# A change to a kernel

A Trainium2 kernel in raw Bass. Each change is traced through the code before it is run; then its result is given, and at the end why.

## The inputs

From the reference program:

~~~python
kernel_name = 'mk_xattn_ffn_d2_seqx_r4_5e1875'
~~~

The reference program's inputs, by name, type and shape:

~~~text
x: float32 [4, 512, 256]
ctx_1024: float32 [4, 512, 256]
L0_xattn_Wq: float32 [256, 16]
L0_xattn_bq: float32 [16]
L0_xattn_Wk: float32 [256, 16]
L0_xattn_bk: float32 [16]
L0_xattn_Wv: float32 [256, 16]
L0_xattn_bv: float32 [16]
L0_xattn_Wc: float32 [256, 256]
L0_xattn_bc: float32 [256]
L0_xattn_Wo: float32 [256, 256]
L0_xattn_bo: float32 [256]
L0_ffn_gate_w: float32 [8, 256]
L0_ffn_w_up: float32 [8, 512, 256]
L0_ffn_w_down: float32 [8, 256, 512]
L0_ffn_expert_bias: float32 [8]
L1_xattn_Wq: float32 [256, 256]
L1_xattn_bq: float32 [256]
L1_xattn_Wk: float32 [256, 256]
L1_xattn_bk: float32 [256]
L1_xattn_Wv: float32 [256, 256]
L1_xattn_bv: float32 [256]
L1_xattn_Wo: float32 [256, 256]
L1_xattn_bo: float32 [256]
L1_ffn_Wg: float32 [256, 12]
L1_ffn_Wup: float32 [12, 256, 1024]
L1_ffn_bup: float32 [12, 1024]
L1_ffn_Wdown: float32 [12, 1024, 256]
L1_ffn_bdown: float32 [12, 256]
~~~

## The kernel

This version passes the check below. Parts that the changes do not touch are left out, as marked.

~~~python
from contextlib import ExitStack
import numpy as np
# ... lines 3 to 8 stand in the diff
ALU = mybir.AluOpType
ACT = mybir.ActivationFunctionType
AX = mybir.AxisListType
P = 128
B, S, D = 4, 512, 256
NT = B * S // P
TB = S // P
KC = D // P
NH = 16
DH = D // NH
HG = 4
SLOTW = 32
EPS = 1e-5
BT = 256
E0, K0, H0 = 8, 2, 512
E1, K1, H1 = 12, 3, 1024
NB0 = (B * S * K0 // BT + E0 - 1 + 1) // 2 * 2
NB1 = (B * S * K1 // BT + E1 - 1 + 1) // 2 * 2
C_ID, C_TRI, C_ONE, C_CAUSAL, C_HEAD, C_FOLD, C_IE, C_IB, C_SEL, C_END = np.cumsum(
# ... lines 28 to 41 left out
class Chain:
    def __init__(self, engine, sem):
        self.engine, self.sem, self.base, self.turn, self.per, self.n = engine, sem, 0, 0, 0, 0
    def enter(self, turn, per):
        self.base, self.turn, self.per, self.n = self.base + self.n, turn, per, 0
    def leave(self, turns):
        assert self.n == self.per, (self.n, self.per)
        self.base, self.turn, self.per, self.n = self.base + turns * self.per, 0, 0, 0
    def link(self, ins):
        self.n += 1
        ins.then_inc(self.sem, 1)
        self.engine.wait_ge(self.sem, self.turn * self.per + (self.base + self.n))
STOP = 9
def build(nc, A, out):
    with ExitStack() as ctx:
        def sb(name, shape, dt=F32):
            return ctx.enter_context(nc.sbuf_tensor(name, shape, dt))
        def sem(name):
            return ctx.enter_context(nc.semaphore(name))
        bank = [ctx.enter_context(nc.psum_tensor(f"bank{i}", [P, 512], F32)) for i in range(8)]
        sorted_x = nc.dram_tensor("sorted_x", (NB1 * BT, D), F32, kind="Internal").ap()
        sorted_y = nc.dram_tensor("sorted_y", (NB1 * BT, D), F32, kind="Internal").ap()
        con = sb("con", [P, C_END])
        ident = con[:, C_ID:C_TRI]
        before = con[:, C_TRI:C_ONE]
# ... lines 67 to 79 left out
        weff = sb("weff", [DH + 1, D])
        gw0 = sb("gw0", [P, KC, E0])
        eb0 = sb("eb0", [P, E0])
        wq1, wk1, wv1, wo1 = (sb(n, [P, KC, D]) for n in ("wq1", "wk1", "wv1", "wo1"))
        bq1, bk1 = sb("bq1", [P, KC]), sb("bk1", [P, KC])
        bv1, bo1 = sb("bv1", [P, D]), sb("bo1", [P, D])
# ... lines 86 to 94 stand in the diff
        rstd = sb("rstd", [P, TB])
# ... lines 96 to 127 stand in the diff
        idx8 = sb("idx8", [P, NT, 8], U32)
        idxf = sb("idxf", [P, NT, 8])
        hot = [sb(f"hot{k}", [P, NT, E1]) for k in range(K1)]
        sel = sb("sel", [P, NT, E1])
        slot = sb("slot", [P, NT, E1])
        runs = sb("runs", [P, NT + 1, E1])
        work = sb("work", [P, NT, E1])
        wtop = sb("wtop", [P, K1, NT])
        wsum = sb("wsum", [P, NT])
        slotf = sb("slotf", [P, K1, NT])
        sloti = sb("sloti", [P, K1, NT], I32)
        nblk = sb("nblk", [P, E1])
        nblki = sb("nblki", [P, E1], I32)
        upto = sb("upto", [P, E1])
# ... lines 142 to 150 stand in the diff
        setup_done = sem("setup_done")
        dve_turn, sp_turn = sem("dve_turn"), sem("sp_turn")
        zeroed = sem("zeroed")
        fold_psum, fold_ready = sem("fold_psum"), sem("fold_ready")
        var_ready, std_ready, xn_ready = sem("var_ready"), sem("std_ready"), sem("xn_ready")
        xt_psum, xnT_ready = sem("xt_psum"), sem("xnT_ready")
# ... lines 157 to 170 left out
        route = []
        moe = []
        for i in range(2):
            route.append({n: sem(f"{n}_{i}") for n in (
# ... lines 175 to 181 stand in the diff
        out_v = out.rearrange("b (t p) d -> p (b t) d", p=P)
        def row(ap, n, parts=P):
            return ap.rearrange("(a n) -> a n", a=1).broadcast_to((parts, n)) if parts > 1 else ap.rearrange("(a n) -> a n", a=1)
        loads = [
            (con[:, :], A["con"]),
# ... lines 187 to 210 left out
        LAYERS = [dict(E=E0, K=K0, H=H0, NB=NB0, up=A["up0"], dn=A["dn0"]),
                  dict(E=E1, K=K1, H=H1, NB=NB1, up=A["up1"], dn=A["L1_ffn_Wdown"])]
        @block.sync
        def _(sp):
            for dst, src in loads:
                sp.dma_start(dst, src).then_inc(weights_in, 16)
            def ctx_load(b, layer):
                sp.dma_start(ctxT[:, :, :], A["ctxT"].rearrange("(c p) n -> p c n", p=P)[:, :, bass.ts(b, S)]).then_inc(ctx_in, 16)
            ctx_load(0, 0)
            with sp.Fori(1, B) as b:
                sp.wait_ge(v_ready, b)
                sp.sem_inc(sp_turn, 1)
                sp.wait_ge(qk_ready, 2 * b)
                sp.sem_inc(sp_turn, 1)
# ... lines 225 to 259 stand in the diff
                store(NB - 1, 1)
            if STOP >= 2:
                expert_loads(0)
            if STOP >= 3:
                sp.wait_ge(route[0]["combined"], 1)
                ctx_load(0, 1)
                with sp.Fori(1, B) as b:
                    sp.wait_ge(k1_ready, 2 * b)
                    sp.sem_inc(sp_turn, 1)
                    sp.wait_ge(v1_ready, 2 * b)
                    sp.sem_inc(sp_turn, 1)
# ... lines 271 to 274 left out
        def _(pe):
# ... lines 276 to 335 left out
            def ranks(i):
                L, R = LAYERS[i], route[i]
                pe.wait_ge(R["sel_ready"], 1)
                n = NT * L["E"]
                s = sel[:, :, :].rearrange("p t e -> p (t e)")[:, 0:n]
                pe.matmul(bank[0][:, 0:n], before, s, start=True, stop=True)
# ... lines 342 to 387 stand in the diff
            if STOP >= 3:
                pe.nop().then_inc(pt1_psum, 6)
                pe.nop().then_inc(ot_psum, 2)
                with pe.Fori(0, B) as b:
                    pe.wait_ge(ctx_in, b * 16 + 16 * (B + 1))
# ... lines 393 to 483 left out
        def _(act):
# ... lines 485 to 492 left out
            with act.Fori(0, B) as b:
# ... lines 494 to 499 left out
                for q in range(TB):
                    act.wait_ge(negmax0, 4 * b + q + 1)
                    act.activation(p0[:, q, :], bank[q][:, :], ACT.Exp, bias=negmax[:, 0, q:q + 1],
                                   accum_out=rowsum[:, q:q + 1]).then_inc(probs0, 1)
                act.wait_ge(pt0_psum, b + 1)
                for k in range(2):
                    act.activation(pT0[:, k, :], bank[4 + k][:, :], ACT.Copy).then_inc(pt0_act, 1)
                act.wait_ge(o0_psum, b + 1)
                act.activation(oT0, bank[0][0:DH + 1, :], ACT.Copy).then_inc(o0_ready, 1)
                ln_std(2 * b + 1)
                ln_turned(2 * b + 1, 6)
            def gates(i):
                R = route[i]
                if i == 0:
                    act.wait_ge(logits_ready, B)
                    n = NT * E0
                    act.activation(keys[:, :, :].rearrange("p t e -> p (t e)")[:, 0:n],
                                   logits[:, :, :].rearrange("p t e -> p (t e)")[:, 0:n], ACT.Sigmoid).then_inc(R["exp_ready"], 1)
                else:
                    act.wait_ge(R["exp_in"], 1)
# ... lines 520 to 548 stand in the diff
            if STOP >= 3:
                act.nop().then_inc(probs1, 3)
                act.nop().then_inc(pt1_act, 2)
                act.nop().then_inc(ot_taken, 1)
                with act.Fori(0, B) as b:
                    for c in range(KC):
                        act.wait_ge(kv1_psum, 4 * b + (c + 1))
                        act.activation(kT1[:, c, :], bank[5 + c][:, :], ACT.Identity, bias=bk1[:, c:c + 1]).then_inc(k1_ready, 1)
# ... lines 557 to 563 left out
                    def exps(h):
                        act.wait_ge(pt1_psum, b * (3 * NH) + (3 * h + 3))
                        for part, tiles in enumerate(((3,), (2,), (1, 0))):
                            act.wait_ge(negmax1, b * (3 * NH) + (3 * h + part + 1))
                            at = 0
                            for q in tiles:
                                w = (q + 1) * P
                                last = act.activation(p1[:, h % 2, QOFF[q]:QOFF[q] + w], bank[part][:, at:at + w], ACT.Exp,
                                                      bias=negmax[:, h % 2, q:q + 1])
# ... lines 573 to 604 left out
        def _(pool):
# ... lines 606 to 610 left out
            def scatter(i):
                L, R = LAYERS[i], route[i]
# ... lines 613 to 615 left out
                for k in range(L["K"]):
                    for t in range(NT):
                        src = xw[k][:, t, :] if i == 0 else xn[:, t, :]
                        pool.indirect_dma_start(sorted_x, bass.IndirectOffsetOnAxis(sloti[:, k, t:t + 1].bitcast(U32), 0),
                                                src, None).then_inc(R["scattered"], 16)
            def gather(i):
                L, R = LAYERS[i], route[i]
                pool.wait_ge(moe[i]["store_even"], 16 * (L["NB"] // 2 + 1))
                pool.wait_ge(moe[i]["store_odd"], 16 * (L["NB"] // 2 + 1))
                for t in range(NT):
                    if t >= 4:
                        pool.wait_ge(R["combined"], t - 3)
                    for k in range(L["K"]):
                        pool.indirect_dma_start(gat[:, t % 4, k, :], None, sorted_y[0:L["NB"] * BT, :],
                                                bass.IndirectOffsetOnAxis(sloti[:, k, t:t + 1].bitcast(U32), 0)).then_inc(R[f"gathered{t % 4}"], 16)
            if STOP >= 2:
                scatter(0)
                gather(0)
            if STOP >= 4:
                scatter(1)
# ... lines 636 to 653 stand in the diff
                last.then_inc(xn_ready, 1)
            dve.memset(eps[:, :], EPS)
            dve.memset(zeros[:, :], 0.0)
            dve.memset(v0[:, :, DH:DH + 1], 1.0)
# ... lines 658 to 660 left out
            dve.tensor_scalar(bq1[:, :], bq1[:, :], 0.25, None, ALU.mult)
            dve.tensor_scalar(bq0[:, :], bq0[:, :], 0.25, None, ALU.mult).then_inc(setup_done, 1)
            dve.wait_ge(fold_psum, 1)
            dve.tensor_copy(wcT[:, 0, 0:DH], bank[0][:, 0:DH])
            dve.tensor_copy(wcT[:, 1, 0:DH], bank[1][:, 0:DH]).then_inc(fold_ready, 1)
# ... lines 666 to 672 stand in the diff
                dve.wait_ge(kv_psum, 2 * b + 2)
                dve.tensor_tensor(v0[:, :, 0:DH], bank[2][:, 0:TB * DH].rearrange("p (k d) -> p k d", k=TB),
                                  bv0[:, :].unsqueeze(1).broadcast_to((P, TB, DH)), ALU.add).then_inc(v_ready, 1)
                for q in range(TB):
                    dve.wait_ge(scores0, 4 * b + q + 1)
                    dve.tensor_reduce(negmax[:, 0, q:q + 1], bank[q][:, :], AX.X, ALU.max, negate=True).then_inc(negmax0, 1)
                dve.wait_ge(pt0_psum, b + 1)
# ... lines 680 to 697 stand in the diff
                E, K, NB = L["E"], L["K"], L["NB"]
                def view(t):
                    return t[:, :, :].rearrange("p t e -> p (t e)")[:, 0:NT * E].rearrange("p (t e) -> p t e", t=NT)
                lg, ky, se, sl, wk = (view(t) for t in (logits, keys, sel, slot, work))
# ... lines 702 to 727 stand in the diff
                    for k in range(K):
# ... lines 729 to 785 stand in the diff
                K = L["K"]
                for t in range(NT):
                    dve.wait_ge(R[f"gathered{t % 4}"], 16 * K * (t // 4 + 1))
                    for k in range(K):
                        g = gat[:, t % 4, k, :]
                        if i == 0:
                            last = dve.tensor_tensor(x[:, t, :], x[:, t, :], g, ALU.add)
# ... lines 793 to 799 stand in the diff
                router(0)
                experts(0)
                combine(0)
            if STOP >= 3:
                dve.memset(v1[:, :, :, :], 0.0).then_inc(v1_cleared, 1)
                dve.wait_ge(v1_cleared, 1)
                dve.memset(v1[:, :, :, DH:DH + 1], 1.0)
# ... lines 807 to 813 stand in the diff
                    for k in range(2):
                        dve.wait_ge(kv1_psum, 4 * b + (3 + k))
                        for j in range(2):
                            last = dve.tensor_tensor(v1[:, 2 * k + j, :, 0:DH],
                                                     bank[k][:, j * D:(j + 1) * D].rearrange("p (h d) -> p h d", h=NH),
# ... lines 819 to 821 left out
                    for h in range(NH):
                        dve.tensor_scalar(kz[:, h, :], kT1[:, h // 8, :], headmask[:, h % 8:h % 8 + 1], None, ALU.mult).then_inc(kz_ready, 1)
                    def maxima(h):
                        for part, tiles in enumerate(((3,), (2,), (1, 0))):
                            dve.wait_ge(scores1, b * (3 * NH) + (3 * h + part + 1))
# ... lines 827 to 832 left out
                    def take_probs(h):
                        s = (h // HG % 2) * HG + h % HG
                        dve.wait_ge(ot_psum, b * 4 + (h // HG + 1))
                        dve.wait_ge(pt1_psum, b * (3 * NH) + (3 * h + 7))
                        dve.tensor_copy(pT1[:, s, 0:512], bank[3][:, :]).then_inc(pt1_dve, 1)
# ... lines 838 to 844 stand in the diff
                    maxima(0)
                    for h in range(NH):
                        if h < NH - 1:
                            maxima(h + 1)
                        take_probs(h)
                        if h % HG == 1 and h > 1:
                            normalise(h // HG - 1)
                    normalise(3)
                    for q in range(TB):
# ... lines 854 to 868 stand in the diff
                combine(1)
            dve.nop().then_inc(out_done, 1)
STEPS_ATTN0 = 7
STEPS_ATTN1 = 11
# ... lines 873 to 893 left out
~~~

## The check

Each version is built for the chip and then run in the instruction-level simulator with its race detector on. The run must end, and the outputs must be finite and agree with the reference within bounds. A version can fail by a data race, a semaphore race, a deadlock, NaN or inf, wrong values, a read of memory that it has not written, or a refusal by the build. The simulator fills memory that was never written with NaN and refuses most reads of bytes that still belong to an earlier tile.

## Change 1, to the kernel above

~~~diff
--- before.py
+++ after.py
@@ -3,6 +3,7 @@
 import concourse.bass as bass
 from concourse import mybir
 F32 = mybir.dt.float32
+F32R = mybir.dt.float32r
 BF16 = mybir.dt.bfloat16
 I32 = mybir.dt.int32
 U32 = mybir.dt.uint32
@@ -86,9 +87,6 @@
         gw1 = sb("gw1", [P, KC, E1])
         x = sb("x", [P, NT, D])
         xn = sb("xn", [P, NT, D])
-        ctxT = sb("ctxT", [P, KC, S])
-        xnb = sb("xnb", [P, TB, D])
-        xnT = sb("xnT", [P, KC, S])
         stats = sb("stats", [P, TB, 6])
         mv = sb("mv", [P, TB, 2])
         std = sb("std", [P, TB])
@@ -96,32 +94,6 @@
         negmax = sb("negmax", [P, 2, TB])
         rowsum = sb("rowsum", [P, TB])
         rinv = sb("rinv", [P, TB])
-        regA = sb("regA", [P, 16 * S])
-        regB = sb("regB", [P, 10 * 1024 + 256 * 0])
-        qT0, kT0 = regA[0:DH, 0:512], regA[0:DH, 512:1024]
-        v0 = regA[:, 1024:1024 + TB * 17].rearrange("p (k d) -> p k d", k=TB)
-        p0 = regA[:, 2048:4096].rearrange("p (q k) -> p q k", q=TB)
-        pT0 = regA[:, 4096:6144].rearrange("p (k q) -> p k q", k=TB)
-        oT0 = regA[0:DH + 1, 6144:6656]
-        kz = regA[:, :].rearrange("p (h k) -> p h k", h=NH)
-        PW = S * (TB + 1) // 2
-        pT1 = regB[:, 0:8 * PW].rearrange("p (s w) -> p s w", s=8)
-        p1 = sb("p1", [P, 2, PW])
-        qT1, kT1 = sb("qT1", [P, KC, S]), sb("kT1", [P, KC, S])
-        v1 = sb("v1", [P, TB, NH, SLOTW])
-        oTs = sb("oTs", [P, S])
-        o1 = sb("o1", [P, TB, D])
-        oT1 = sb("oT1", [P, KC, S])
-        orec = sb("orec", [P, TB, HG])
-        wup = [regB[:, i * 4096:i * 4096 + 2048] for i in range(2)]
-        wdn = [regB[:, i * 4096 + 2048:i * 4096 + 4096] for i in range(2)]
-        hid = [regA[:, i * 2048:(i + 1) * 2048] for i in range(2)]
-        relu = [regA[:, 4096 + i * 512:4096 + (i + 1) * 512] for i in range(2)]
-        xsc = [p1[:, :, :].rearrange("p a w -> p (a w)")[:, i * 512:(i + 1) * 512] for i in range(2)]
-        xT = [p1[:, :, :].rearrange("p a w -> p (a w)")[:, 1024 + i * 512:1024 + (i + 1) * 512] for i in range(2)]
-        ysb = [oT1[:, i, :] for i in range(2)]
-        bup = [sb(f"bup{i}", [P, H1 // P]) for i in range(2)]
-        bdn = [sb(f"bdn{i}", [P, D]) for i in range(2)]
         logits = sb("logits", [P, NT, E1])
         keys = sb("keys", [P, NT, E1])
         top8 = sb("top8", [P, NT, 8])
@@ -142,9 +114,44 @@
         past = sb("past", [1, NB1, E1])
         owner = sb("owner", [1, NB1])
         owneri = sb("owneri", [1, NB1], I32)
-        xw = [regA[:, 0:4096].rearrange("p (t d) -> p t d", t=NT),
-              regA[:, 4096:8192].rearrange("p (t d) -> p t d", t=NT)]
-        gat = regB[:, 0:4 * K1 * D].rearrange("p (r k d) -> p r k d", r=4, k=K1)
+        with ExitStack() as scope:
+            def ab(name, shape, dt=F32):
+                return scope.enter_context(nc.sbuf_tensor(name, shape, dt))
+            regA = ab("regA", [P, 16 * S])
+            kz = regA[:, :].rearrange("p (h k) -> p h k", h=NH)
+            qT0, kT0 = regA[0:DH, 0:512], regA[0:DH, 512:1024]
+            v0 = regA[:, 1024:1024 + TB * 17].rearrange("p (k d) -> p k d", k=TB)
+            p0 = regA[:, 2048:4096].rearrange("p (q k) -> p q k", q=TB)
+            pT0 = regA[:, 4096:6144].rearrange("p (k q) -> p k q", k=TB)
+            oT0 = regA[0:DH + 1, 6144:6656]
+            xw = [regA[:, 0:4096].rearrange("p (t d) -> p t d", t=NT),
+                  regA[:, 4096:8192].rearrange("p (t d) -> p t d", t=NT)]
+            PW = S * (TB + 1) // 2
+            pT1 = ab("pT1", [P, 8, PW])
+            gat = pT1[:, :, :].rearrange("p s w -> p (s w)")[:, 0:4 * K1 * D].rearrange("p (r k d) -> p r k d", r=4, k=K1)
+            p1 = ab("p1", [P, 2, PW])
+            qT1, kT1 = ab("qT1", [P, KC, S]), ab("kT1", [P, KC, S])
+            v1 = ab("v1", [P, TB, NH, SLOTW])
+            oTs = ab("oTs", [P, S])
+            o1 = ab("o1", [P, TB, D])
+            oT1 = ab("oT1", [P, KC, S])
+            orec = ab("orec", [P, TB, HG])
+            ctxT = ab("ctxT", [P, KC, S])
+            xnb = ab("xnb", [P, TB, D])
+            xnT = ab("xnT", [P, KC, S])
+        with ExitStack() as scope:
+            def mb(name, shape, dt=F32):
+                return scope.enter_context(nc.sbuf_tensor(name, shape, dt))
+            xT = [mb(f"xT{i}", [P, 2, 512], F32R) for i in range(2)]
+            hid = [mb(f"hid{i}", [P, 2, 2048], F32R) for i in range(2)]
+            hraw = [mb(f"hraw{i}", [P, 512]) for i in range(2)]
+            xsc = [mb(f"xsc{i}", [P, 512]) for i in range(2)]
+            ysb = [mb(f"ysb{i}", [P, 512]) for i in range(2)]
+            bup = [mb(f"bup{i}", [P, H1 // P]) for i in range(2)]
+            bdn = [mb(f"bdn{i}", [P, D]) for i in range(2)]
+            wraw = [mb("wraw_up", [P, 2048]), mb("wraw_down", [P, 2048])]
+            wup = [mb(f"wup{i}", [P, 2, 2048], F32R) for i in range(2)]
+            wdn = [mb(f"wdn{i}", [P, 2, 2048], F32R) for i in range(2)]
         weights_in = sem("weights_in")
         ctx_in = sem("ctx_in")
         dve_step = sem("dve_step")
@@ -175,7 +182,9 @@
                 "gate_ready", "sel_ready", "rank_psum", "slots_ready", "owner_ready", "scattered",
                 "exp_in", "exp_ready", "gathered0", "gathered1", "gathered2", "gathered3", "combined")})
             moe.append({n: sem(f"{n}_{i}") for n in (
-                "load_even", "load_odd", "xt_psum", "xT_ready", "up_psum", "h_ready", "relu_ready", "y_psum",
+                "up_in", "down_in", "x_even", "x_odd", "bias_even", "bias_odd", "dbias_even", "dbias_odd",
+                "xt_psum", "x_high", "xT_ready", "up_high", "up_ready", "down_high", "down_ready",
+                "up_psum", "relu_ready", "h_raw", "h_ready", "y_psum",
                 "y_ready", "store_even", "store_odd")})
         block = ctx.enter_context(nc.Block())
         x_in = A["x"].rearrange("b (t p) d -> p (b t) d", p=P)
@@ -225,35 +234,63 @@
                 ctx_load(b, 0)
             def expert_loads(i):
                 L, M, R = LAYERS[i], moe[i], route[i]
-                ht = L["H"] // P
-                sp.wait_ge(R["owner_ready"], 1)
-                sp.wait_ge(R["scattered"], 16 * NT * L["K"])
-                def load(j, turn, par):
-                    sp.wait_ge(M["y_ready"], j + 1)
+                HT, NB = L["H"] // P, L["NB"]
+                CH = HT // 2
+                NW = KC * L["H"]
+                def hold(s, value):
+                    sp.wait_ge(s, value)
                     sp.sem_inc(sp_turn, 1)
-                    e = sp.value_load(owneri[0:1, bass.ds(j, 1)], min_val=0, max_val=L["E"] - 1)
-                    s = M["load_odd" if par else "load_even"]
-                    sp.dma_start(xsc[par].rearrange("p (i d) -> p i d", i=2),
-                                 sorted_x[bass.ts(j, BT), :].rearrange("(i p) d -> p i d", p=P)).then_inc(s, 16)
-                    sp.dma_start(wup[par][:, 0:KC * L["H"]].rearrange("p (c n) -> p c n", c=KC),
-                                 L["up"][bass.ds(e, 1)].rearrange("a (c p) n -> p (a c) n", p=P)).then_inc(s, 16)
-                    sp.dma_start(wdn[par][:, 0:ht * D].rearrange("p (c n) -> p c n", c=ht),
-                                 L["dn"][bass.ds(e, 1)].rearrange("a (c p) n -> p (a c) n", p=P)).then_inc(s, 16)
+                def expert(j):
+                    return sp.value_load(owneri[0:1, bass.ds(j, 1)], min_val=0, max_val=L["E"] - 1)
+                def load_up(j, par):
+                    first = isinstance(j, int)
+                    e = expert(j)
+                    if not first or j >= 1:
+                        hold(M["up_ready"], 2 * j)
+                    sp.dma_start(wraw[0][:, 0:NW].rearrange("p (c n) -> p c n", c=KC),
+                                 L["up"][bass.ds(e, 1)].rearrange("a (c p) n -> p (a c) n", p=P)).then_inc(M["up_in"], 16)
+                    if first and j == 0:
+                        sp.wait_ge(R["scattered"], 16 * NT * L["K"])
+                    if not first or j >= 2:
+                        hold(M["xt_psum"], j + (-1))
+                    sp.dma_start(xsc[par][:, :].rearrange("p (i d) -> p i d", i=2),
+                                 sorted_x[bass.ts(j, BT), :].rearrange("(i p) d -> p i d", p=P)).then_inc(M[("x_even", "x_odd")[par]], 16)
                     if i == 1:
-                        sp.dma_start(bup[par][:, :], A["bup1T"][bass.ds(e, 1)].rearrange("a p n -> p (a n)")).then_inc(s, 16)
-                        sp.dma_start(bdn[par][:, :], A["L1_ffn_bdown"][bass.ds(e, 1)].broadcast_to((P, D))).then_inc(s, 16)
+                        hold(M["h_raw"], j * CH if (not first or j) else CH)
+                        sp.dma_start(bup[par][:, :], A["bup1T"][bass.ds(e, 1)].rearrange("a p n -> p (a n)")).then_inc(M[("bias_even", "bias_odd")[par]], 16)
+                def load_down(j, par):
+                    e = expert(j)
+                    if not isinstance(j, int) or j >= 1:
+                        hold(M["down_ready"], 2 * j)
+                    sp.dma_start(wraw[1][:, 0:NW].rearrange("p (c n) -> p c n", c=HT),
+                                 L["dn"][bass.ds(e, 1)].rearrange("a (c p) n -> p (a c) n", p=P)).then_inc(M["down_in"], 16)
+                    return e
+                def load_bias(j, par, e):
+                    hold(M["y_ready"], j + 1)
+                    if i == 1:
+                        sp.dma_start(bdn[par][:, :], A["L1_ffn_bdown"][bass.ds(e, 1)].broadcast_to((P, D))).then_inc(M[("dbias_even", "dbias_odd")[par]], 16)
                 def store(j, par):
                     sp.dma_start(sorted_y[bass.ts(j, BT), :].rearrange("(i p) d -> p i d", p=P),
-                                 ysb[par].rearrange("p (i d) -> p i d", i=2)).then_inc(M["store_odd" if par else "store_even"], 16)
-                NB = L["NB"]
+                                 ysb[par][:, :].rearrange("p (i d) -> p i d", i=2)).then_inc(M[("store_even", "store_odd")[par]], 16)
                 sp.sem_inc(M["store_even"], 16)
                 sp.sem_inc(M["store_odd"], 16)
-                load(0, 0, 0)
-                load(1, 0, 1)
-                with sp.Fori(1, NB // 2) as t:
-                    for par in range(2):
-                        load(2 * t + par, t, par)
-                        store(2 * t + (par - 2), par)
+                sp.wait_ge(R["owner_ready"], 1)
+                load_up(0, 0)
+                load_bias(0, 0, load_down(0, 0))
+                load_up(1, 1)
+                load_bias(1, 1, load_down(1, 1))
+                load_up(2, 0)
+                def step(s, par, last=False):
+                    e = load_down(s + 2, par)
+                    if not last:
+                        load_up(s + 3, 1 - par)
+                    load_bias(s + 2, par, e)
+                    store(s, par)
+                with sp.Fori(0, (NB - 4) // 2) as t:
+                    step(2 * t, 0)
+                    step(2 * t + 1, 1)
+                step(NB - 4, 0)
+                step(NB - 3, 1, last=True)
                 sp.wait_ge(M["y_ready"], NB + 1)
                 store(NB - 2, 0)
                 sp.wait_ge(M["y_ready"], NB + 2)
@@ -342,46 +379,58 @@
                 pe.matmul(bank[1][:, 0:n], ones, s, start=True, stop=True).then_inc(R["rank_psum"], 1)
             def experts(i):
                 L, M, R = LAYERS[i], moe[i], route[i]
-                HT = L["H"] // P
+                HT, NB = L["H"] // P, L["NB"]
                 CH = HT // 2
-                NB = L["NB"]
+                PARTS = ((0, 0), (0, 1), (1, 0))
                 pe.nop().then_inc(M["y_psum"], 2)
+                pe.nop().then_inc(M["up_psum"], 2 * CH)
                 pe.wait_ge(R["slots_ready"], 1)
-                def up(j, turn, par):
-                    pe.wait_ge(M["load_odd" if par else "load_even"], (turn + 1) * (16 * (5 if i else 3)))
+                def turn(j, n, par):
+                    pe.wait_ge(M[("x_even", "x_odd")[par]], n * 16 + 16)
                     for c in range(KC):
                         for t in range(2):
                             last = pe.transpose(bank[0][:, c * BT + t * P:c * BT + (t + 1) * P],
                                                 xsc[par][:, t * D + c * P:t * D + (c + 1) * P], ident)
                     last.then_inc(M["xt_psum"], 1)
+                def up(j, par):
                     pe.wait_ge(M["xT_ready"], j + 1)
+                    pe.wait_ge(M["up_ready"], 2 * j + 2)
                     for ch in range(CH):
-                        pe.wait_ge(M["h_ready"], j * CH + (ch + 1))
+                        pe.wait_ge(M["h_raw"], j * CH + (ch + 1))
                         for m in range(2):
                             h = 2 * ch + m
                             for c in range(KC):
-                                last = pe.matmul(bank[1 + ch][:, m * BT:(m + 1) * BT],
-                                                 wup[par][:, c * L["H"] + h * P:c * L["H"] + (h + 1) * P],
-                                                 xT[par][:, c * BT:(c + 1) * BT], start=(c == 0), stop=(c == KC - 1))
+                                for w, v in PARTS:
+                                    last = pe.matmul(bank[1 + ch][:, m * BT:(m + 1) * BT],
+                                                     wup[par][:, w, c * L["H"] + h * P:c * L["H"] + (h + 1) * P],
+                                                     xT[par][:, v, c * BT:(c + 1) * BT],
+                                                     start=(c == 0 and w + v == 0), stop=(c == KC - 1 and w == 1))
                         last.then_inc(M["up_psum"], 1)
-                def down(j, turn, par):
-                    pe.wait_ge(M["h_ready"], j * CH + 2 * CH)
+                def down(j, par):
+                    pe.wait_ge(M["down_ready"], 2 * j + 2)
+                    pe.wait_ge(M["h_ready"], j * CH + (CH + 2))
                     pe.wait_ge(M["y_ready"], j + 1)
                     for t in range(2):
                         for h in range(HT):
-                            last = pe.matmul(bank[5 + par][:, t * D:(t + 1) * D],
-                                             hid[par][:, h * BT + t * P:h * BT + (t + 1) * P],
-                                             wdn[par][:, h * D:(h + 1) * D], start=(h == 0), stop=(h == HT - 1))
+                            for v, w in PARTS:
+                                last = pe.matmul(bank[5 + par][:, t * D:(t + 1) * D],
+                                                 hid[par][:, v, h * BT + t * P:h * BT + (t + 1) * P],
+                                                 wdn[par][:, w, h * D:(h + 1) * D],
+                                                 start=(h == 0 and w + v == 0), stop=(h == HT - 1 and v == 1))
                     last.then_inc(M["y_psum"], 1)
-                up(0, 0, 0)
+                turn(0, 0, 0)
+                up(0, 0)
+                turn(1, 0, 1)
                 with pe.Fori(0, NB // 2 - 1) as t:
-                    up(2 * t + 1, t, 1)
-                    down(2 * t, t, 0)
-                    up(2 * t + 2, t + 1, 0)
-                    down(2 * t + 1, t, 1)
-                up(NB - 1, NB // 2 - 1, 1)
-                down(NB - 2, NB // 2 - 1, 0)
-                down(NB - 1, NB // 2 - 1, 1)
+                    up(2 * t + 1, 1)
+                    turn(2 * t + 2, t + 1, 0)
+                    down(2 * t, 0)
+                    up(2 * t + 2, 0)
+                    turn(2 * t + 3, t + 1, 1)
+                    down(2 * t + 1, 1)
+                up(NB - 1, 1)
+                down(NB - 2, 0)
+                down(NB - 1, 1)
             if STOP >= 2:
                 ranks(0)
                 experts(0)
@@ -520,29 +569,58 @@
                     act.activation(wtop[:, :, :], wtop[:, :, :], ACT.Exp).then_inc(R["exp_ready"], 1)
             def experts(i):
                 L, M = LAYERS[i], moe[i]
-                HT = L["H"] // P
+                HT, NB = L["H"] // P, L["NB"]
                 CH = HT // 2
-                act.nop().then_inc(M["h_ready"], CH)
-                def hidden(j, turn, par):
-                    act.wait_ge(M["y_psum"], j + 1)
-                    if i == 1:
-                        act.wait_ge(M["load_odd" if par else "load_even"], (turn + 1) * 80)
+                HALF = KC * L["H"] // 2
+                def high_up(j, par, half):
+                    if half == 0:
+                        act.wait_ge(M["up_in"], j * 16 + 16)
+                        act.wait_ge(M["up_psum"], j * CH + CH)
+                    cols = slice(half * HALF, (half + 1) * HALF)
+                    act.activation(wup[par][:, 0, cols], wraw[0][:, cols], ACT.Copy).then_inc(M["up_high"], 1)
+                def high_down(j, par, half):
+                    if half == 0:
+                        act.wait_ge(M["down_in"], j * 16 + 16)
+                        act.wait_ge(M["y_psum"], j + 1)
+                    cols = slice(half * HALF, (half + 1) * HALF)
+                    act.activation(wdn[par][:, 0, cols], wraw[1][:, cols], ACT.Copy).then_inc(M["down_high"], 1)
+                def high_x(j, par):
+                    act.wait_ge(M["xt_psum"], j + 1)
+                    act.activation(xT[par][:, 0, :], bank[0][:, :], ACT.Copy).then_inc(M["x_high"], 1)
+                def hidden(j, n, par, ch):
+                    act.wait_ge(M["up_psum"], j * CH + (2 * CH + ch + 1))
+                    act.wait_ge(M["h_ready"], j * CH + (ch + 1))
+                    if i == 0:
+                        act.activation(hraw[ch % 2][:, :], bank[1 + ch][:, :], ACT.Relu).then_inc(M["relu_ready"], 1)
+                        act.wait_ge(M["relu_ready"], j * CH + (ch + 1))
+                        act.activation(hraw[ch % 2][:, :], hraw[ch % 2][:, :], ACT.Square).then_inc(M["h_raw"], 1)
+                    else:
+                        if ch == 0:
+                            act.wait_ge(M[("bias_even", "bias_odd")[par]], n * 16 + 16)
+                        for m in range(2):
+                            h = 2 * ch + m
+                            last = act.activation(hraw[ch % 2][:, m * BT:(m + 1) * BT], bank[1 + ch][:, m * BT:(m + 1) * BT],
+                                                  ACT.Gelu, bias=bup[par][:, h:h + 1])
+                        last.then_inc(M["h_raw"], 1)
+                def step(j, n, par, more=True):
+                    work = [lambda: high_down(j + 1, 1 - par, 0), lambda: high_down(j + 1, 1 - par, 1)]
+                    if more:
+                        work += [lambda: high_up(j + 2, par, 0), lambda: high_up(j + 2, par, 1)]
                     for ch in range(CH):
-                        act.wait_ge(M["up_psum"], j * CH + (ch + 1))
-                        if i == 0:
-                            act.activation(relu[ch % 2], bank[1 + ch][:, :], ACT.Relu).then_inc(M["relu_ready"], 1)
-                            act.wait_ge(M["relu_ready"], j * CH + (ch + 1))
-                            act.activation(hid[par][:, 2 * ch * BT:(2 * ch + 2) * BT], relu[ch % 2], ACT.Square).then_inc(M["h_ready"], 1)
-                        else:
-                            for m in range(2):
-                                h = 2 * ch + m
-                                last = act.activation(hid[par][:, h * BT:(h + 1) * BT], bank[1 + ch][:, m * BT:(m + 1) * BT],
-                                                      ACT.Gelu, bias=bup[par][:, h:h + 1])
-                            last.then_inc(M["h_ready"], 1)
-                act.wait_ge(route[i]["scattered"], 16 * NT * L["K"])
-                with act.Fori(0, L["NB"] // 2) as t:
-                    hidden(2 * t, t, 0)
-                    hidden(2 * t + 1, t, 1)
+                        for w in work[ch * len(work) // CH:(ch + 1) * len(work) // CH]:
+                            w()
+                        hidden(j + 1, n, 1 - par, ch)
+                    if more:
+                        high_x(j + 2, par)
+                act.nop().then_inc(M["h_raw"], CH)
+                high_up(0, 0, 0)
+                high_up(0, 0, 1)
+                high_x(0, 0)
+                step(-1, 0, 1)
+                with act.Fori(0, NB // 2 - 1) as t:
+                    step(2 * t, t, 0)
+                    step(2 * t + 1, t + 1, 1)
+                step(NB - 2, NB // 2 - 1, 0, more=False)
             if STOP >= 2:
                 gates(0)
                 experts(0)
@@ -636,18 +714,18 @@
                 gather(1)
         @block.vector
         def _(dve):
-            ch = Chain(dve, dve_step)
+            chn = Chain(dve, dve_step)
             def layer_norm(n, src, dsts):
                 dve.sem_inc(dve_turn, 1)
                 for t in range(TB):
                     last = dve.bn_stats(stats[:, t, :], src(t))
-                ch.link(last)
+                chn.link(last)
                 dve.sem_inc(dve_turn, 1)
                 for t in range(TB):
                     last = dve.bn_aggr(mv[:, t, :], stats[:, t, :])
                 last.then_inc(var_ready, 1)
                 dve.wait_ge(std_ready, n + 1)
-                ch.link(dve.reciprocal(rstd[:, :], std[:, :]))
+                chn.link(dve.reciprocal(rstd[:, :], std[:, :]))
                 for dst in dsts:
                     for t in range(TB):
                         last = dve.tensor_scalar(dst(t), src(t), mv[:, t, 0:1], rstd[:, t:t + 1], ALU.subtract, ALU.mult)
@@ -666,7 +744,7 @@
             dve.wait_ge(fold_psum, 2)
             dve.tensor_copy(weff[:, :], bank[2][0:DH + 1, 0:D]).then_inc(fold_ready, 1)
             with dve.Fori(0, B) as b:
-                ch.enter(b, STEPS_ATTN0)
+                chn.enter(b, STEPS_ATTN0)
                 tile = lambda t: x[:, bass.ds(b * TB + t, 1), :].rearrange("p a d -> p (a d)")
                 ntile = lambda t: xn[:, bass.ds(b * TB + t, 1), :].rearrange("p a d -> p (a d)")
                 layer_norm(2 * b, tile, [lambda t: xnb[:, t, :]])
@@ -680,18 +758,18 @@
                 for k in range(2, 4):
                     dve.tensor_copy(pT0[:, k, :], bank[4 + k][:, :]).then_inc(pt0_dve, 1)
                 dve.wait_ge(probs0, 4 * b + 4)
-                ch.link(dve.reciprocal(rinv[:, :], rowsum[:, :]))
+                chn.link(dve.reciprocal(rinv[:, :], rowsum[:, :]))
                 for q in range(TB):
                     if q % 2 == 0:
                         dve.wait_ge(attn0, 2 * b + (q // 2 + 1))
                     last = dve.scalar_tensor_tensor(tile(q), bank[1 + q // 2][:, (q % 2) * D:(q % 2 + 1) * D],
                                                     rinv[:, q:q + 1], tile(q), ALU.mult, ALU.add)
-                ch.link(last)
+                chn.link(last)
                 layer_norm(2 * b + 1, tile, [ntile, lambda t: xnb[:, t, :]])
                 dve.wait_ge(logits_psum, b + 1)
                 lo = logits[:, :, :].rearrange("p t e -> p (t e)")[:, 0:NT * E0].rearrange("p (b n) -> p b n", b=B)
-                ch.link(dve.tensor_copy(lo[:, bass.ds(b, 1), :].rearrange("p a n -> p (a n)"), bank[3][:, 0:TB * E0]))
-            ch.leave(B)
+                chn.link(dve.tensor_copy(lo[:, bass.ds(b, 1), :].rearrange("p a n -> p (a n)"), bank[3][:, 0:TB * E0]))
+            chn.leave(B)
             dve.nop().then_inc(logits_ready, B)
             def router(i):
                 L, R = LAYERS[i], route[i]
@@ -702,26 +780,26 @@
                 hots = [view(h) for h in hot]
                 if i == 0:
                     dve.wait_ge(R["exp_ready"], 1)
-                    ch.link(dve.tensor_tensor(lg, ky, eb0[:, :].unsqueeze(1).broadcast_to((P, NT, E)), ALU.add))
+                    chn.link(dve.tensor_tensor(lg, ky, eb0[:, :].unsqueeze(1).broadcast_to((P, NT, E)), ALU.add))
                 for t in range(NT):
                     last = dve.max(top8[:, t, :], lg[:, t, :])
-                ch.link(last)
+                chn.link(last)
                 for t in range(NT):
                     last = dve.max_index(idx8[:, t, :], top8[:, t, :], lg[:, t, :])
-                ch.link(last)
-                ch.link(dve.tensor_copy(idxf[:, :, :], idx8[:, :, :]))
+                chn.link(last)
+                chn.link(dve.tensor_copy(idxf[:, :, :], idx8[:, :, :]))
                 for k in range(K):
                     last = dve.tensor_tensor(hots[k], con[:, C_IE:C_IE + E].unsqueeze(1).broadcast_to((P, NT, E)),
                                              idxf[:, :, k:k + 1].broadcast_to((P, NT, E)), ALU.is_equal)
-                ch.link(last)
-                ch.link(dve.tensor_tensor(se, hots[0], hots[1], ALU.add))
+                chn.link(last)
+                chn.link(dve.tensor_tensor(se, hots[0], hots[1], ALU.add))
                 if K == 3:
-                    ch.link(dve.tensor_tensor(se, se, hots[2], ALU.add))
+                    chn.link(dve.tensor_tensor(se, se, hots[2], ALU.add))
                 dve.nop().then_inc(R["sel_ready"], 1)
                 if i == 0:
                     for k in range(K):
-                        ch.link(dve.tensor_tensor(wk, hots[k], ky, ALU.mult))
-                        ch.link(dve.tensor_reduce(wtop[:, k, :], wk, AX.X, ALU.add))
+                        chn.link(dve.tensor_tensor(wk, hots[k], ky, ALU.mult))
+                        chn.link(dve.tensor_reduce(wtop[:, k, :], wk, AX.X, ALU.add))
                     for k in range(K):
                         dve.tensor_tensor(xw[k], xn[:, :, :], wtop[:, k, :].unsqueeze(2).broadcast_to((P, NT, D)), ALU.mult)
                 else:
@@ -729,57 +807,91 @@
                         last = dve.tensor_tensor(wtop[:, k, :], top8[:, :, k], top8[:, :, 0], ALU.subtract)
                     last.then_inc(R["exp_in"], 1)
                     dve.wait_ge(R["exp_ready"], 1)
-                    ch.link(dve.tensor_tensor(wsum[:, :], wtop[:, 0, :], wtop[:, 1, :], ALU.add))
-                    ch.link(dve.tensor_tensor(wsum[:, :], wsum[:, :], wtop[:, 2, :], ALU.add))
-                    ch.link(dve.reciprocal(wsum[:, :], wsum[:, :]))
-                    ch.link(dve.tensor_tensor(wtop[:, :, :], wtop[:, :, :], wsum[:, :].unsqueeze(1).broadcast_to((P, K1, NT)), ALU.mult))
+                    chn.link(dve.tensor_tensor(wsum[:, :], wtop[:, 0, :], wtop[:, 1, :], ALU.add))
+                    chn.link(dve.tensor_tensor(wsum[:, :], wsum[:, :], wtop[:, 2, :], ALU.add))
+                    chn.link(dve.reciprocal(wsum[:, :], wsum[:, :]))
+                    chn.link(dve.tensor_tensor(wtop[:, :, :], wtop[:, :, :], wsum[:, :].unsqueeze(1).broadcast_to((P, K1, NT)), ALU.mult))
                 dve.wait_ge(R["rank_psum"], 1)
-                ch.link(dve.memset(runs[:, 0, 0:E], 0.0))
+                chn.link(dve.memset(runs[:, 0, 0:E], 0.0))
                 for t in range(NT):
-                    ch.link(dve.tensor_tensor(runs[:, t + 1, 0:E], bank[1][:, t * E:(t + 1) * E], runs[:, t, 0:E], ALU.add))
-                ch.link(dve.tensor_scalar(nblki[:, 0:E], runs[:, NT, 0:E], 1.0 / BT, (BT / 2 - 0.5) / BT, ALU.mult, ALU.add))
-                ch.link(dve.tensor_copy(nblk[:, 0:E], nblki[:, 0:E]))
-                ch.link(dve.tensor_copy(upto[:, 0:1], nblk[:, 0:1]))
+                    chn.link(dve.tensor_tensor(runs[:, t + 1, 0:E], bank[1][:, t * E:(t + 1) * E], runs[:, t, 0:E], ALU.add))
+                chn.link(dve.tensor_scalar(nblki[:, 0:E], runs[:, NT, 0:E], 1.0 / BT, (BT / 2 - 0.5) / BT, ALU.mult, ALU.add))
+                chn.link(dve.tensor_copy(nblk[:, 0:E], nblki[:, 0:E]))
+                chn.link(dve.tensor_copy(upto[:, 0:1], nblk[:, 0:1]))
                 for e in range(1, E):
-                    ch.link(dve.tensor_tensor(upto[:, e:e + 1], upto[:, e - 1:e], nblk[:, e:e + 1], ALU.add))
-                ch.link(dve.tensor_tensor(past[:, 0:NB, 0:E], con[0:1, C_IB:C_IB + NB].unsqueeze(2).broadcast_to((1, NB, E)),
+                    chn.link(dve.tensor_tensor(upto[:, e:e + 1], upto[:, e - 1:e], nblk[:, e:e + 1], ALU.add))
+                chn.link(dve.tensor_tensor(past[:, 0:NB, 0:E], con[0:1, C_IB:C_IB + NB].unsqueeze(2).broadcast_to((1, NB, E)),
                                           upto[0:1, 0:E].unsqueeze(1).broadcast_to((1, NB, E)), ALU.is_ge))
-                ch.link(dve.tensor_reduce(owner[:, 0:NB], past[:, 0:NB, 0:E], AX.X, ALU.add))
+                chn.link(dve.tensor_reduce(owner[:, 0:NB], past[:, 0:NB, 0:E], AX.X, ALU.add))
                 dve.tensor_scalar(owneri[:, 0:NB], owner[:, 0:NB], float(E - 1), None, ALU.min).then_inc(R["owner_ready"], 1)
-                ch.link(dve.tensor_tensor(upto[:, 0:E], upto[:, 0:E], nblk[:, 0:E], ALU.subtract))
-                ch.link(dve.tensor_scalar(upto[:, 0:E], upto[:, 0:E], float(BT), None, ALU.mult))
-                ch.link(dve.tensor_tensor(sl, bank[0][:, 0:NT * E].rearrange("p (t e) -> p t e", t=NT), runs[:, 0:NT, 0:E], ALU.add))
-                ch.link(dve.tensor_tensor(sl, sl, upto[:, 0:E].unsqueeze(1).broadcast_to((P, NT, E)), ALU.add))
+                chn.link(dve.tensor_tensor(upto[:, 0:E], upto[:, 0:E], nblk[:, 0:E], ALU.subtract))
+                chn.link(dve.tensor_scalar(upto[:, 0:E], upto[:, 0:E], float(BT), None, ALU.mult))
+                chn.link(dve.tensor_tensor(sl, bank[0][:, 0:NT * E].rearrange("p (t e) -> p t e", t=NT), runs[:, 0:NT, 0:E], ALU.add))
+                chn.link(dve.tensor_tensor(sl, sl, upto[:, 0:E].unsqueeze(1).broadcast_to((P, NT, E)), ALU.add))
                 for k in range(K):
-                    ch.link(dve.tensor_tensor(wk, hots[k], sl, ALU.mult))
-                    ch.link(dve.tensor_reduce(slotf[:, k, :], wk, AX.X, ALU.add))
+                    chn.link(dve.tensor_tensor(wk, hots[k], sl, ALU.mult))
+                    chn.link(dve.tensor_reduce(slotf[:, k, :], wk, AX.X, ALU.add))
                 dve.tensor_copy(sloti[:, 0:K, :], slotf[:, 0:K, :]).then_inc(R["slots_ready"], 1)
             def experts(i):
                 L, M, R = LAYERS[i], moe[i], route[i]
-                NB = L["NB"]
+                HT, NB = L["H"] // P, L["NB"]
+                CH = HT // 2
+                HALF = KC * L["H"] // 2
                 dve.nop().then_inc(M["y_ready"], 2)
-                def take_x(j, par):
-                    dve.wait_ge(M["xt_psum"], j + 1)
-                    dve.tensor_copy(xT[par], bank[0][:, :]).then_inc(M["xT_ready"], 1)
-                def take_y(j, turn, par):
+                dve.nop().then_inc(M["h_ready"], 2)
+                def low_up(j, par, half):
+                    cols = slice(half * HALF, (half + 1) * HALF)
+                    dve.wait_ge(M["up_high"], 2 * j + (half + 1))
+                    dve.tensor_tensor(wup[par][:, 1, cols], wraw[0][:, cols], wup[par][:, 0, cols].bitcast(F32),
+                                      ALU.subtract).then_inc(M["up_ready"], 1)
+                def low_down(j, par, half):
+                    cols = slice(half * HALF, (half + 1) * HALF)
+                    dve.wait_ge(M["down_high"], 2 * j + (half + 1))
+                    dve.tensor_tensor(wdn[par][:, 1, cols], wraw[1][:, cols], wdn[par][:, 0, cols].bitcast(F32),
+                                      ALU.subtract).then_inc(M["down_ready"], 1)
+                def low_x(j, par):
+                    dve.wait_ge(M["x_high"], j + 1)
+                    dve.tensor_tensor(xT[par][:, 1, :], bank[0][:, :], xT[par][:, 0, :].bitcast(F32), ALU.subtract).then_inc(M["xT_ready"], 1)
+                def hidden(j, par, ch):
+                    cols = slice(ch * 512, (ch + 1) * 512)
+                    dve.wait_ge(M["h_raw"], j * CH + (CH + ch + 1))
+                    dve.wait_ge(M["y_psum"], j + 1)
+                    chn.link(dve.tensor_copy(hid[par][:, 0, cols], hraw[ch % 2][:, :]))
+                    dve.tensor_tensor(hid[par][:, 1, cols], hraw[ch % 2][:, :], hid[par][:, 0, cols].bitcast(F32),
+                                      ALU.subtract).then_inc(M["h_ready"], 1)
+                def take_y(j, n, par):
                     dve.wait_ge(M["y_psum"], j + 3)
-                    dve.wait_ge(M["store_odd" if par else "store_even"], 16 * turn + 16)
+                    dve.wait_ge(M[("store_even", "store_odd")[par]], n * 16 + 16)
                     if i == 0:
-                        last = dve.tensor_copy(ysb[par], bank[5 + par][:, :])
+                        last = dve.tensor_copy(ysb[par][:, :], bank[5 + par][:, :])
                     else:
-                        dve.wait_ge(M["load_odd" if par else "load_even"], 80 * turn + 80)
-                        last = dve.tensor_tensor(ysb[par].rearrange("p (i d) -> p i d", i=2),
+                        dve.wait_ge(M[("dbias_even", "dbias_odd")[par]], n * 16 + 16)
+                        last = dve.tensor_tensor(ysb[par][:, :].rearrange("p (i d) -> p i d", i=2),
                                                  bank[5 + par][:, :].rearrange("p (i d) -> p i d", i=2),
                                                  bdn[par][:, :].unsqueeze(1).broadcast_to((P, 2, D)), ALU.add)
                     last.then_inc(M["y_ready"], 1)
-                take_x(0, 0)
+                def step(j, n, par, first=False, more=True):
+                    work = [lambda: low_down(j + 1, 1 - par, 0), lambda: low_down(j + 1, 1 - par, 1)]
+                    if more:
+                        work += [lambda: low_up(j + 2, par, 0), lambda: low_up(j + 2, par, 1)]
+                    for ch in range(CH):
+                        for w in work[ch * len(work) // CH:(ch + 1) * len(work) // CH]:
+                            w()
+                        hidden(j + 1, 1 - par, ch)
+                    if more:
+                        low_x(j + 2, par)
+                    if not first:
+                        take_y(j, n, par)
+                low_up(0, 0, 0)
+                low_up(0, 0, 1)
+                low_x(0, 0)
+                step(-1, 0, 1, first=True)
                 with dve.Fori(0, NB // 2 - 1) as t:
-                    take_x(2 * t + 1, 1)
-                    take_y(2 * t, t, 0)
-                    take_x(2 * t + 2, 0)
-                    take_y(2 * t + 1, t, 1)
-                take_x(NB - 1, 1)
-                take_y(NB - 2, NB // 2 - 1, 0)
+                    chn.enter(t, 2 * CH)
+                    step(2 * t, t, 0)
+                    step(2 * t + 1, t, 1)
+                chn.leave(NB // 2 - 1)
+                step(NB - 2, NB // 2 - 1, 0, more=False)
                 take_y(NB - 1, NB // 2 - 1, 1)
             def combine(i):
                 L, R = LAYERS[i], route[i]
@@ -793,7 +905,7 @@
                         else:
                             last = dve.scalar_tensor_tensor(x[:, t, :], g, wtop[:, k, t:t + 1], x[:, t, :], ALU.mult, ALU.add)
                         if k < K - 1:
-                            ch.link(last)
+                            chn.link(last)
                     last.then_inc(R["combined"], 1)
                 dve.wait_ge(R["combined"], NT)
             if STOP >= 2:
@@ -807,7 +919,7 @@
                 dve.nop().then_inc(pt1_dve, 1)
                 dve.nop().then_inc(o_taken, 1)
                 with dve.Fori(0, B) as b:
-                    ch.enter(b, STEPS_ATTN1)
+                    chn.enter(b, STEPS_ATTN1)
                     tile = lambda t: x[:, bass.ds(b * TB + t, 1), :].rearrange("p a d -> p (a d)")
                     ntile = lambda t: xn[:, bass.ds(b * TB + t, 1), :].rearrange("p a d -> p (a d)")
                     layer_norm(2 * b + 2 * B, tile, [lambda t: xnb[:, t, :]])
@@ -838,7 +950,7 @@
                     def normalise(g):
                         dve.wait_ge(o_psum, b * 4 + (g + 1))
                         o = bank[7][:, :].rearrange("p (q i d) -> p q i d", q=TB, i=HG)
-                        ch.link(dve.reciprocal(orec[:, :, :], o[:, :, :, DH]))
+                        chn.link(dve.reciprocal(orec[:, :, :], o[:, :, :, DH]))
                         dve.tensor_tensor(o1[:, :, g * HG * DH:(g + 1) * HG * DH].rearrange("p q (i d) -> p q i d", i=HG),
                                           o[:, :, :, 0:DH], orec[:, :, :].unsqueeze(3).broadcast_to((P, TB, HG, DH)),
                                           ALU.mult).then_inc(o_taken, 1)
@@ -854,15 +966,15 @@
                         if q % 2 == 0:
                             dve.wait_ge(attn1, 2 * b + (q // 2 + 1))
                         last = dve.tensor_tensor(tile(q), bank[5 + q // 2][:, (q % 2) * D:(q % 2 + 1) * D], tile(q), ALU.add)
-                    ch.link(last)
+                    chn.link(last)
                     for q in range(TB):
                         last = dve.tensor_tensor(tile(q), tile(q), bo1[:, :], ALU.add)
-                    ch.link(last)
+                    chn.link(last)
                     layer_norm(2 * b + (2 * B + 1), tile, [ntile, lambda t: xnb[:, t, :]])
                     dve.wait_ge(logits_psum, b + (B + 1))
                     lo = logits[:, :, :].rearrange("p (b t) e -> p b (t e)", b=B)
-                    ch.link(dve.tensor_copy(lo[:, bass.ds(b, 1), :].rearrange("p a n -> p (a n)"), bank[7][:, 0:TB * E1]))
-                ch.leave(B)
+                    chn.link(dve.tensor_copy(lo[:, bass.ds(b, 1), :].rearrange("p a n -> p (a n)"), bank[7][:, 0:TB * E1]))
+                chn.leave(B)
             if STOP >= 4:
                 router(1)
                 experts(1)
~~~

### Trace

1. The hunks, in order.
- Names: `F32R` is added.
- Memory: `ctxT`, `xnb`, `xnT`, `regA`, `regB` and the MoE views leave the persistent area. One `ExitStack` holds attention tiles and closes. A second, starting at the same address, holds `xT`, `hid`, `hraw`, `xsc`, `ysb`, `bup`, `bdn`, `wraw`, `wup`, `wdn`.
- Semaphores: `moe` gets 23 names per layer.
- SP: loads are split into up, x, bias, down and dbias; stores follow.
- PE: `turn`, `up` and `down` use three products, banks 0, 1 to 4, 5 and 6.
- ACT: high parts and activations into `hraw`.
- DVE: low parts, `hid`, `take_y`; the `Chain` variable `ch` becomes `chn`.

2. Layout in bytes per partition, relative to the scope start.
- Attention: `regA` 0-32768, `pT1` to 73728, `p1` to 83968, `qT1`/`kT1` to 92160, `v1` to 100352, `oTs` to 102400, `o1` to 106496, `oT1` to 110592, `orec` to 110656, `ctxT` to 114752, `xnb` to 118848, `xnT` to 122944.
- MoE: `xT` 0-8192, `hid` to 40960, `hraw` to 45056, `xsc` to 49152, `ysb` to 53248, `bup` to 53312, `bdn` to 55360, `wraw` to 71744, `wup` to 104512, `wdn` to 137280.
- The old equivalents came to 125056, so growth is 12224. The width of `con` and lines 67 to 79 are not printed, so the total cannot be formed; what is visible (`x`, `xn` 32768, four weights 8192, small routing tiles) leaves room below the roughly 208 KiB the Trainium skill gives as usable ("SBUF").

3. Can a MoE write hit scatter sources? `xw` is 0-32768, under `xT` and `hid`. ACT's wait on `scattered` is removed. `high_x(0)` waits `xt_psum` 1, PE's `turn(0)` waits `x_even` 16, and SP issues that load after `sp.wait_ge(R["scattered"], 16 * NT * L["K"])`. `hid` is written later still. The early `wraw` load lands at 55360, outside `xw`. Closed.

4. Does early weight traffic hit attention data? In layer 0, `wdn[0]` (104512-120896) covers `ctxT`, `xnb` and part of `xnT`. It is written after `down_in`, which follows `owner_ready`, which follows DVE's `rank_psum` wait; PE had issued its logits matmuls earlier. The Trainium skill says matmuls complete in program order ("TensorE"). Layer 1's `wraw` over `pT1` has the same chain.

5. The way back: `gat` is 32768-45056, over `hid[1]` and `hraw`. Gathers wait `16 * (NB // 2 + 1)` on both store semaphores: all stores, hence all `take_y` and all `down`. `ctx_load(0, 1)` waits `combined`, behind those gathers. `v1` is memset only after `combine(0)`. `ysb` has been read by those stores. Closed.

6. SP counts. NB is 24 and 36; CH is 2 and 4. The prologue loads up 0,1,2 and down 0,1. `step(s)` loads down s+2 and up s+3. `step(NB-4)` loads up NB-1, and `step(NB-3, last=True)` loads down NB-1. `hold(up_ready, 2*j)` means both halves of block j-1 are consumed, so one `wraw` buffer and one `up_in` suffice. x waits `xt_psum` j-1, which is `turn(j-2)`. `bup` waits `h_raw` j·CH: the nop's CH plus blocks 0 to j-2. `bdn` waits `y_ready` j+1, which is `take_y(j-2)`. Each parity semaphore therefore has one DMA in flight, as the Trainium skill wants ("DMA").

7. `wup` reuse: `high_up(j)` waits `up_psum` j·CH+CH. With 2·CH preset, finishing `up(j-2)` gives 2·CH+(j-1)·CH, equal. `wdn` and `hid` wait `y_psum` j+1; preset 2 plus `down(0..j-2)` is j+1. PE's `h_raw` wait j·CH+ch+1 is the nop CH plus hidden (j-1, ch), freeing bank 1+ch. For `hraw[ch % 2]` with g=j·CH+ch, ACT waits `h_ready` g+1; preset 2 plus g-1 entries is g+1, and entry g-2 is the last of them. All exact.

8. Bank 0: ACT's `high_x` then DVE's `low_x` (waits `x_high`), so they do not read the bank together. `turn(j+1)` follows `up(j)`, which waited `xT_ready` j+1. Ranks' banks 0 and 1 are released by `slots_ready`. `high_x(j)` overwrites `xT[par]` only after hidden(j-1) waited `up_psum`, beyond `up(j-2)`. No collision.

9. Accumulation: up starts at c=0 with (0,0) and stops at c=1 with w=1, the last product. Down starts at h=0 with (0,0) and stops at (1,0). The m and t groups share a bank but run one after another, so the later `start` clears no open sum. Products are high·high, high·low and low·high; only low·low is dropped. Both operands are `F32R`, and `bitcast(F32)` lets the low part take the exact difference. `low_x` has one PSUM input, and its outputs are in SBUF. Legal.

10. Is there a cycle?
- First trip: SP up 0, x 0, down 0. ACT `high_up(0)`, DVE `low_up(0)`; `up_ready` 2 frees up 1. PE `turn(0)`, ACT/DVE x, `up(0)`. ACT `high_down(0)`, hidden(0,0), with DVE in the same interleaving.
- Step 0: `high_up(2)` needs `up_in` 48; SP has passed `down_ready` 2 and `up_ready` 4. `high_x(2)` needs `turn(2)`, after `up(1)`.
- Middle s: SP needs `down_ready` 2s+4, `up_ready` 2s+6, `h_raw` (s+3)·CH, then `y_ready` s+3, all produced in step s. Step s needs only loads from SP step s-1 or earlier.
- `take_y(s)` needs `down(s)`, after `turn(s+2)`, whose x came in SP step s-1.
- Last: `step(NB-2, more=False)` with CH=4 slices work 0:0, 0:1, 1:1, 1:2. `down(NB-2)` needs `low_down(NB-2)` from the step before. No cycle.

11. Chain: `step(-1)` makes CH links; `enter(t, 2 * CH)` folds them into base, each trip makes 2·CH, and `leave(NB // 2 - 1)` matches. Attention counts stay 7 and 11 (layer norms give 4; 3 others, or 4 normalises plus 3). The DVE copy of the high part is linked before the subtraction reads it, which the DRAIN alone would not order according to the Trainium skill ("VectorE"). ACT's Relu to Square has `relu_ready`.

12. Stores: `take_y(j, n)` waits n·16+16, with 16 preset, so store j-2 is complete before `ysb` is overwritten. Semaphores grow by 24, and those visible stay below the 256 on the core, of which some are reserved.

13. No fault is found. The riskiest access is the MoE scope over `xw`, closed by the `scattered` wait before the first x load. Remaining risk lies in unprinted tile sizes and in builder handling of `F32R` and the added `value_load`s. The forecast is a pass.

Verdict before the run: it passes the check (chance of passing: 80 in 100).

### Result

The version passed the check.

## Why change 1 passed

A near version read memory that it had not written, or went out of bounds:

~~~text
RuntimeError: Attempt to read data for sbuf tensor owneri (id: 63) accessed memory that's uninitialized
~~~

From that version to this one:

~~~diff
--- before.py
+++ after.py
@@ -146,5 +146,4 @@
             hid = [mb(f"hid{i}", [P, 2, 2048], F32R) for i in range(2)]
             hraw = [mb(f"hraw{i}", [P, 512]) for i in range(2)]
-            relu = mb("relu", [P, 512])
             xsc = [mb(f"xsc{i}", [P, 512]) for i in range(2)]
             ysb = [mb(f"ysb{i}", [P, 512]) for i in range(2)]
@@ -276,4 +275,5 @@
                 sp.sem_inc(M["store_even"], 16)
                 sp.sem_inc(M["store_odd"], 16)
+                sp.wait_ge(R["owner_ready"], 1)
                 load_up(0, 0)
                 load_bias(0, 0, load_down(0, 0))
@@ -592,7 +592,7 @@
                     act.wait_ge(M["h_ready"], j * CH + (ch + 1))
                     if i == 0:
-                        act.activation(relu[:, :], bank[1 + ch][:, :], ACT.Relu).then_inc(M["relu_ready"], 1)
+                        act.activation(hraw[ch % 2][:, :], bank[1 + ch][:, :], ACT.Relu).then_inc(M["relu_ready"], 1)
                         act.wait_ge(M["relu_ready"], j * CH + (ch + 1))
-                        act.activation(hraw[ch % 2][:, :], relu[:, :], ACT.Square).then_inc(M["h_raw"], 1)
+                        act.activation(hraw[ch % 2][:, :], hraw[ch % 2][:, :], ACT.Square).then_inc(M["h_raw"], 1)
                     else:
                         if ch == 0:
~~~

The change moves the wait on `scattered` behind the first weight load, so that wait no longer stands before the first read of `owneri`. In `load_up`, `e = expert(j)` runs `sp.value_load(owneri[0:1, ...])` first. `sp.wait_ge(R["scattered"], ...)` comes only after the `wraw[0]` DMA, and j=0 has no `up_ready` hold.

What keeps the read right is `sp.wait_ge(R["owner_ready"], 1)` before `load_up(0, 0)`. It is met by the increment attached to DVE's `tensor_scalar(owneri[:, 0:NB], ...)`. The semaphore is per layer, so layer 1 waits for its own write too.

The near version lacks that line in `expert_loads`, and its message names `owneri` as uninitialized. The only printed reads of `owneri` are these `value_load`s, so the first one, in `load_up(0, 0)`, is very likely the reader. The `relu` edits touch neither `owneri` nor its order. The deciding rule is in the code and the message: another engine's read needs a wait that covers the producer's write, here the one on `owner_ready`. Without the wait, layer 1 could read layer 0's owners, which are initialized but stale; not run.

On a chip. No chip run of this version is shown, and a pass in the simulator leaves that open.

The trace in hindsight. The forecast was right. Steps 6, 7 and 10 decided it by matching presets and waits: `up_psum` j·CH+CH, `h_ready` g+1, SP step s fed by compute step s. Step 4 relied on the right line, "which follows `owner_ready`", but used it only for buffer overlap; no step asked who writes `owneri` before the first `value_load`, which is where the near version broke. Step 2 rested on left-out tile sizes, and step 13 left open the builder's handling of `F32R` and the `value_load`s. The pass settles both for this build and simulator only.

To carry over. When a change splits a load routine and moves one of its opening waits later, list every read that now comes before the moved wait, register loads of indices included, and find the semaphore wait that still covers each.
